# A change to a kernel

A Trainium2 kernel in raw Bass. Each change is traced through the code before it is run; then its result is given, and at the end why.

## The inputs

The reference program's inputs, by name, type and shape:

~~~text
L0_attn_x: float32 [2, 512, 256]
L0_attn_Wq: float32 [256, 256]
L0_attn_Wk: float32 [256, 256]
L0_attn_Wv: float32 [256, 256]
L0_attn_Wo: float32 [256, 256]
L0_ffn_gate_w: float32 [8, 256]
L0_ffn_gate_b: float32 [8]
L0_ffn_bias: float32 [8]
L0_ffn_w1: float32 [8, 176, 256]
L0_ffn_b1: float32 [8, 176]
L0_ffn_w2: float32 [8, 256, 176]
L0_ffn_b2: float32 [8, 256]
L0_c: float32 [2, 256]
L0_wmod: float32 [256, 1536]
L1_attn_wq: float32 [256, 256]
L1_attn_bq: float32 [256]
L1_attn_wk: float32 [256, 256]
L1_attn_bk: float32 [256]
L1_attn_wv: float32 [256, 256]
L1_attn_bv: float32 [256]
L1_attn_wo: float32 [256, 256]
L1_attn_bo: float32 [256]
L1_ffn_norm_w: float32 [256]
L1_ffn_gate_w: float32 [16, 256]
L1_ffn_gate_b: float32 [16]
L1_ffn_w1: float32 [16, 512, 256]
L1_ffn_b1: float32 [16, 512]
L1_ffn_w2: float32 [16, 256, 256]
L1_ffn_b2: float32 [16, 256]
L1_c: float32 [2, 256]
L1_wmod: float32 [256, 1536]
~~~

## The kernel

This version passes the check below. Parts that the changes do not touch are left out, as marked.

~~~python
from contextlib import ExitStack
import concourse.bass as bass
from concourse import mybir
P = 128
D = 256
KD = D // P
B = 2
S = 512
T = B * S
NT = T // P
TB = S // P
H = 16
HD = D // H
HG = 4
NG = B * H // HG
# ... lines 16 to 20 left out
EPS = 1e-5
LN_CLAMP = 0.25
PK = [0, 512, 1024, 896]
PTW = 1280
# ... lines 25 to 28 left out
U32 = mybir.dt.uint32
# ... lines 30 to 32 left out
EXPERTS = [8, 16]
TOPK = [2, 4]
HB = [192, 512]
HK = [96, 128]
HALF = 256
ALPHA = 1.702
LIMIT = 7.0
# ... lines 40 to 45 stand in the diff
POOL_STEADY = 11
# ... lines 47 to 53 stand in the diff
        def sb(name, shape, dt=F32):
            return ctx.enter_context(nc.sbuf_tensor(name, shape, dt))
        def sem(name):
            return ctx.enter_context(nc.semaphore(name))
        def sems(name, n=2):
            return [sem(f"{name}{i}") for i in range(n)]
        x = sb("x", [P, NT, D])
        big = sb("big", [P, BIG_W])
        ptm = sb("ptm", [P, 2 * HG * PTW])
        tok = sb("tok", [P, NT, D])
        feat = sb("feat", [P, KD, T])
        modbc = sb("modbc", [P, B, 4, D])
# ... lines 66 to 69 left out
        wqkv = sb("wqkv", [P, KD, 3 * D])
        wo = sb("wo", [P, KD, D])
        ctxden = sb("ctxden", [P, 2, S])
        consts = sb("consts", [P, CONST_W])
# ... lines 74 to 78 left out
        modcol = sb("modcol", [P, 2, 4, B])
        rows = sb("rows", [P, 3, D])
        qkb = sb("qkb", [P, 4])
        qkb4 = sb("qkb4", [P, 4])
        gbias = sb("gbias", [P, 3, 16])
        gw = sb("gw", [P, 2, KD, 16])
        stats = sb("stats", [P, NT, 6])
        mv = sb("mv", [P, NT, 2])
        rstd = sb("rstd", [P, NT])
        vareps = sb("vareps", [P, NT])
        neghalf = sb("neghalf", [P, NT])
        sumsq = sb("sumsq", [P, NT])
# ... lines 91 to 94 left out
        tmp = sb("tmp", [P, 2, D])
        parts_flat = parts[:, :, :, :, :].rearrange("p a b c d -> p (a b c d)")
        bfull = parts_flat[0:16, 0:2 * BROW[1]].bitcast(F32)
        bparts = parts_flat[0:16, 2 * BROW[1]:5 * BROW[1]].rearrange("p (r c) -> p r c", r=3)
        logit = sb("logit", [P, NT, 16])
        top8 = sb("top8", [P, NT, 8])
        idx8 = sb("idx8", [P, NT, 8], U32)
        idf = sb("idf", [P, NT, 4])
        feat_flat = feat[:, :, :].rearrange("p k t -> p (k t)")
# ... lines 104 to 106 left out
        gate = sb("gate", [P, NT, 4])
        gexp = sb("gexp", [P, NT, 4])
        gsum = sb("gsum", [P, NT])
        grec = sb("grec", [P, NT])
# ... lines 111 to 113 left out
        slot = sb("slot", [P, NT * 16])
        slotf = sb("slotf", [P, NT * 4])
# ... lines 116 to 124 stand in the diff
        te = sb("te", [1, 48], I32)
        half = BIG_W // 2
# ... lines 127 to 135 left out
        xt = ptm[:, o:o + 4 * D].rearrange("p (r c) -> p r c", r=4)
# ... lines 137 to 147 left out
        gb_ = qkf[:, :, D:2 * D]
        gs_ = ctxden[:, :, 0:D]
# ... lines 150 to 155 stand in the diff
        iota_e = consts[:, P:P + 16]
        c128 = consts[:, P + 16:P + 24]
        lower = consts[:, P + 24:P + 280].rearrange("p (a b) -> p a b", a=16)
        iota_t = consts[:, P + 280:P + 328]
        iota_p = consts[:, P + 328:2 * P + 328]
        left = consts[:, 2 * P + 328:2 * P + 328 + NT]
        lane = consts[:, 2 * P + 328 + NT:2 * P + 329 + NT]
# ... lines 163 to 168 left out
        ps = [bank[0][:, 0:512], bank[0][:, 512:1024], bank[1][:, 0:512], bank[1][:, 512:1024]]
# ... lines 170 to 176 left out
        ld_wo = sems("ld_wo")
        ld_small = sem("ld_small")
        ld_bias = sems("ld_bias")
        ld_w_lo = sems("ld_w_lo")
        ld_w_hi = sem("ld_w_hi")
        zeroed = sem("zeroed")
        set_up = sem("set_up")
        silu_done = sem("silu_done")
        silb_done = sems("silb_done")
        mod_ps = sems("mod_ps")
        mod_sb = sems("mod_sb")
        qkb_done = sem("qkb_done")
# ... lines 189 to 199 stand in the diff
        parts_ready = sems("parts_ready")
        spread = sems("spread", 4)
        a_ps = sems("a_ps")
        a_max = sems("a_max")
# ... lines 204 to 206 left out
        m_rows = [sems(f"m_rows{l}_") for l in range(2)]
# ... lines 208 to 210 left out
        ctxden_ready = sems("ctxden_ready")
# ... lines 212 to 218 stand in the diff
        gexp_done = sems("gexp_done")
        rank_ps = sems("rank_ps")
        slots_ready = sems("slots_ready")
# ... lines 222 to 228 stand in the diff
        acc_loaded = sems("acc_loaded")
        rms_in = sem("rms_in")
        rms_out = sem("rms_out")
        tok_ready = sems("tok_ready")
# ... lines 233 to 236 left out
        h_read = sem("h_read")
        sig_in = sem("sig_in")
        sig_done = sem("sig_done")
        gu_done = sem("gu_done")
# ... lines 241 to 258 left out
        A_CHUNKS = [(0, 0, 4), (1, 0, 4), (2, 0, 2), (2, 2, 2), (3, 0, 2), (3, 2, 2)]
        NA = len(A_CHUNKS)
# ... lines 261 to 265 left out
        def a_view(c):
            i, _, n = A_CHUNKS[c]
            w = (i + 1) * P
            full = bank[c % 2][:, :]
# ... lines 270 to 275 stand in the diff
            for b in range(B):
# ... lines 277 to 298 left out
        def _(sp):
# ... lines 300 to 325 left out
            for l in range(2):
# ... lines 327 to 338 left out
                else:
                    sp.wait_ge(qkv_ps[0], len(FILLS))
                    nc.sync.dma_start(wqkv[:, :, :], dram["wqkv"][1]).then_inc(ld_wqkv[1], 16)
                    sp.wait_ge(b_ps[0], NB * NG)
                    nc.sync.dma_start(wmods[1], dram["wmod"][1]).then_inc(ld_mod[1], 16)
                sp.wait_ge(bparts_ready[l], 1)
                sp.wait_ge(pv_ps[l], NG)
                for r in range(3):
                    nc.sync.dma_start(
                        brows[r:r + 1, 0:EXPERTS[l] * BROW[l]].rearrange("p (e c) -> p e c", e=EXPERTS[l]),
                        bparts[0:EXPERTS[l], r, 0:BROW[l]]).then_inc(brows_ready[l], 16)
# ... lines 350 to 356 stand in the diff
                for r in range(4):
                    sp.wait_ge(y_summed[r], TILES_BEFORE[l + 1][r])
                for b in range(B):
# ... lines 360 to 363 left out
            for b in range(B):
                sp.wait_ge(x_new[1], b + 1)
                nc.sync.dma_start(out[b * S:(b + 1) * S, :].rearrange("(t p) c -> p t c", p=P),
                                  x[:, b * TB:(b + 1) * TB, :]).then_inc(stored, 16)
            sp.wait_ge(stored, 16 * B)
        @block.gpsimd
        def _(pool):
            nc.gpsimd.memset(zeros[:, :], 0.0).then_inc(set_up, 1)
# ... lines 372 to 391 stand in the diff
                        pool.wait_ge(xT_ps[l], i - 3)
                    nc.gpsimd.tensor_copy(token_in[:, r:r + 1], token[:, bass.ds(i, 1)]).then_inc(token_picked, 1)
                def pick_out(ii, off):
                    i, r, _ = tile_at(ii, off)
                    pool.wait_ge(y_sb[l], i + 1)
                    if not (isinstance(i, int) and i < 2):
                        _, r2, rnd2 = tile_at(ii, off - 2)
                        pool.wait_ge(y_summed[r2], TILES_BEFORE[l][r2] + 16 * rnd2 + 16)
                    nc.gpsimd.tensor_copy(token_out[:, r:r + 1], token[:, bass.ds(i, 1)]).then_inc(sum_picked, 1)
# ... lines 401 to 429 left out
                pool.wait_ge(rows_stored[l], 16 * B)
                pool.wait_ge(slots_ready[l], 1)
# ... lines 432 to 440 left out
        def _(act):
# ... lines 442 to 460 stand in the diff
                if l == 1:
                    act.wait_ge(qkb_done, 1)
                for n, (kind, b, u) in enumerate(FILLS):
# ... lines 464 to 466 left out
                    src = ps[n % 4]
                    if kind == "v":
                        t = b * TB + 2 * u
                        nc.scalar.activation(vaug[:, t:t + 2, :, 0:HD],
                                             src.rearrange("p (t h d) -> p t h d", t=2, h=H), ACT.Copy).then_inc(v_ready[l], 1)
# ... lines 472 to 480 left out
                    nc.scalar.activation(qkf[:, side, :], src, ACT.Identity, scale=scale, bias=bias).then_inc(act_own, 1)
                    nc.scalar.activation(parts[:, side, unit % 2, 0, :], src, ACT.Identity, scale=scale,
                                         bias=bias).then_inc(qkf_ready[l], 1)
                    m += 1
                def move_context(g):
                    act.wait_ge(pv_ps[l], g + 1)
                    if g >= 2:
# ... lines 488 to 493 stand in the diff
                    if not 0 <= g < NG:
                        continue
                    for c, pieces in enumerate(B_CHUNKS):
# ... lines 497 to 500 left out
                        src = ps[4 + c % 2]
                        j, k, _ = pieces[0]
                        if k == 2:
                            dst = pt[:, g % 2, j:j + 2, PK[2]:PK[2] + 256]
                            src = src.rearrange("p (j q) -> p j q", j=2)
# ... lines 506 to 515 stand in the diff
                    if not (isinstance(i, int) and i < 2):
                        act.wait_ge(h_ps[l], i - 1)
                    nc.scalar.activation(xtT[:, off % 2, :, :].rearrange("p k c -> p (k c)"),
                                         ps[off % 2][:, 0:D], ACT.Copy).then_inc(xT_sb[l], 1)
                def act_hid(ii, off):
                    i, _, _ = tile_at(ii, off)
# ... lines 522 to 564 left out
        def _(dve):
            links = [0]
            def count(ins):
                links[0] += 1
                ins.then_inc(dve_own, 1)
            def settle():
                dve.wait_ge(dve_own, links[0])
            def link(ins):
                count(ins)
                settle()
# ... lines 575 to 585 left out
            def modulation(l):
# ... lines 587 to 590 left out
                for b in range(B):
# ... lines 592 to 600 left out
                    for r, (_, dst) in enumerate(gates):
                        count(nc.vector.scalar_tensor_tensor(dst, dst, LN_CLAMP, tmp[:, r, :], ALU.max, ALU.mult))
                    count(nc.vector.tensor_copy(modbc[:, b, 1, :], ps[2 * b][:, D:2 * D]))
# ... lines 604 to 610 stand in the diff
                for t in range(b * TB, (b + 1) * TB):
# ... lines 612 to 623 stand in the diff
                    dve.wait_ge(ld_small, 64)
                    link(nc.vector.tensor_scalar(qkb4[:, 0:2], qkb[:, 0:2], HD ** -0.5, None, ALU.mult))
# ... lines 626 to 633 left out
                for n, (kind, b, u) in enumerate(FILLS):
                    if kind == "v":
                        if l == 1:
# ... lines 637 to 643 left out
                            ins.then_inc(v_ready[l], 1)
# ... lines 645 to 647 left out
                    link(nc.vector.tensor_tensor(rest, qkf[:, side, :], parts[:, side, r, 0, :], ALU.subtract))
                    link(nc.vector.tensor_copy(parts[:, side, r, 1, :], rest))
                    nc.vector.tensor_tensor(parts[:, side, r, 2, :], rest, parts[:, side, r, 1, :],
# ... lines 651 to 656 stand in the diff
                    if c == 0 and g >= 2:
                        dve.wait_ge(m_ready[l], g - 1)
                    nc.vector.tensor_reduce(mx[:, g % 2, :].rearrange("p (j i) -> p j i", j=HG)[:, j0:j0 + n, i], a_view(c), AX.X,
                                            ALU.max).then_inc(a_max[l], 1)
                def split_maxima(g):
                    dve.wait_ge(a_max[l], NA * (g + 1))
                    link(nc.vector.tensor_scalar(mneg[:, g % 2, 0:16], mx[:, g % 2, :], -1.0, None, ALU.mult))
                    nc.vector.scalar_tensor_tensor(mneg[:, g % 2, 16:32], mx[:, g % 2, :], -1.0, mneg[:, g % 2, 0:16],
                                                   ALU.mult, ALU.subtract).then_inc(m_ready[l], 1)
# ... lines 666 to 670 left out
                def context(g):
# ... lines 672 to 676 left out
                    nc.vector.tensor_tensor(
                        tok[:, b * TB:(b + 1) * TB, hg * 64:(hg + 1) * 64].rearrange("p t (j d) -> p t j d", j=HG),
                        view[:, :, :, 0:HD], rd.unsqueeze(3).broadcast_to([P, TB, HG, HD]),
                        ALU.mult).then_inc(ctx_ready[l], 1)
                for s in range(NG + 2):
# ... lines 682 to 690 left out
                    if s < NG:
# ... lines 692 to 755 stand in the diff
                    oh, idf[:, :, 0:K].unsqueeze(3).broadcast_to([P, NT, K, E]),
                    iota_e[:, 0:E].unsqueeze(1).unsqueeze(1).broadcast_to([P, NT, K, E]), ALU.is_equal))
                ch = chosen[:, 0:NT * E].rearrange("p (t e) -> p t e", t=NT)
                with nc.allow_low_precision(reason="zeros and ones"):
                    nc.vector.tensor_reduce(ch, oh.rearrange("p t k e -> p t e k"), AX.X, ALU.add).then_inc(chosen_ready[l], 1)
                gk = gexp[:, :, 0:K]
                nc.vector.tensor_tensor(gk, top8[:, :, 0:K], top8[:, :, 0:1].broadcast_to([P, NT, K]),
                                        ALU.subtract).then_inc(gexp_in[l], 1)
# ... lines 764 to 770 stand in the diff
                                             c128.unsqueeze(1).broadcast_to([P, E, 8]), ALU.is_gt))
                link(nc.vector.tensor_reduce(ntile[:, 0:E], pk, AX.X, ALU.add))
# ... lines 773 to 785 left out
                link(nc.vector.tensor_copy(place[:, 0:NT * K], slot_i[:, 0:NT * K]))
                link(nc.vector.tensor_tensor(first[:, 0:NT * K], slotf[:, 0:NT * K], place[:, 0:NT * K], ALU.subtract))
# ... lines 788 to 808 stand in the diff
                link(nc.vector.tensor_reduce(tef[:, 0:n], pk, AX.X, ALU.add))
# ... lines 810 to 822 stand in the diff
                    if not (isinstance(i, int) and i < 2):
# ... lines 824 to 826 left out
                def dve_hT(ii, off):
                    i, _, _ = tile_at(ii, off)
# ... lines 829 to 868 left out
                    modulation(1)
# ... lines 870 to 875 stand in the diff
                    nc.vector.tensor_tensor(x[:, rng, :], x[:, rng, :], acc_in[:, 0, rng, :], ALU.add).then_inc(x_new[l], 1)
# ... lines 877 to 880 left out
        def _(pe):
            def modulation(l):
# ... lines 883 to 893 left out
                for b in range(B):
                    for h in range(2):
                        for k in range(KD):
                            last = nc.tensor.matmul(ps[2 * b + h], silb[:, k, b, :],
                                                    wmod[:, k, (h + 1) * 512:(h + 2) * 512],
                                                    start=(k == 0), stop=(k == KD - 1))
# ... lines 900 to 924 stand in the diff
                            for k in range(KD):
                                last = nc.tensor.matmul(ps[n % 4][:, half_t * D:(half_t + 1) * D],
                                                        feat[:, k, t * P:(t + 1) * P], wqkv[:, k, 2 * D:3 * D],
                                                        start=(k == 0), stop=(k == KD - 1))
                    else:
                        lo = (0 if kind == "q" else D) + u * P
                        for k in range(KD):
                            last = nc.tensor.matmul(ps[n % 4], wqkv[:, k, lo:lo + P], feat[:, k, b * S:(b + 1) * S],
                                                    start=(k == 0), stop=(k == KD - 1))
                    last.then_inc(qkv_ps[l], 1)
# ... lines 935 to 982 left out
                def turn_context(g):
# ... lines 984 to 986 left out
                    else:
                        pe.wait_ge(ctx_ready[l], g)
                    for i in range(TB):
                        last = nc.tensor.transpose(ps[7][:, i * P:(i + 1) * P], ctxden[:, g % 2, i * P:(i + 1) * P], ident)
                    last.then_inc(c_tr[l], 1)
                for s in range(NG + 2):
                    if s < NG:
                        scores_by_query(s, 0)
# ... lines 995 to 1000 stand in the diff
                        scores_by_query(s, 2)
                    if 0 <= s - 2 < NG:
                        turn_context(s - 2)
                    for c in range(NB):
                        if 0 <= s - 1 < NG:
# ... lines 1006 to 1030 stand in the diff
                    m = NT - 1 - t
                    nc.tensor.matmul(ps[7][:, (t + 1) * E:NT * E].rearrange("p (m e) -> p m e", m=m), ones_b[:, :],
                                     chosen[:, t * E:(t + 1) * E].unsqueeze(1).broadcast_to([P, m, E]),
                                     start=False, stop=(t == NT - 2))
                for t in range(NT):
                    last = nc.tensor.matmul(ps[5][:, 0:E], ones_b[:, :], chosen[:, t * E:(t + 1) * E],
# ... lines 1037 to 1046 stand in the diff
                def pe_x(ii, off):
                    i, r, rnd = tile_at(ii, off)
# ... lines 1049 to 1051 left out
                    for k in range(KD):
                        last = nc.tensor.transpose(ps[off % 2][:, k * P:(k + 1) * P], xt[:, r, k * P:(k + 1) * P], ident)
                    last.then_inc(xT_ps[l], 1)
# ... lines 1055 to 1120 left out
    rows = np.zeros((e, 2 * HK[l], d), w2.dtype)
    rows[:, :w2.shape[2]] = w2.transpose(0, 2, 1)
    rows = rows.reshape(e, 2, HK[l], d).transpose(2, 0, 1, 3).reshape(HK[l], e, 2 * d)
# ... lines 1124 to 1134 left out
def kernel(**inputs):
# ... lines 1136 to 1141 left out
    consts = np.zeros((P, CONST_W), np.float32)
    consts[:, 0:P] = np.eye(P)
# ... lines 1144 to 1150 stand in the diff
    row, col = np.arange(P)[:, None], np.arange(P)[None, :]
    constb = np.concatenate([np.eye(P), np.where(col > row, BIG_NEG, 0.0), row < col], 1).astype(np.float32)
# ... lines 1153 to 1188 left out
~~~

## The check

Each version is built for the chip and then run in the instruction-level simulator with its race detector on. The run must end, and the outputs must be finite and agree with the reference within bounds. A version can fail by a data race, a semaphore race, a deadlock, NaN or inf, wrong values, a read of memory that it has not written, or a refusal by the build. The simulator fills memory that was never written with NaN and refuses most reads of bytes that still belong to an earlier tile. The race detector takes semaphore waits and drains, with what follows from them, as order. Queue order serves between TensorE's matmuls and transposes, except in the row-tile case below; on another engine it does not order a compute instruction's write after an earlier compute instruction's read, whatever the distance. It also counts as data races, when nothing orders them, two engines on one PSUM bank and 32-partition quadrant, reads included; two matmuls from different row tiles of one tiling mode into one bank and quadrant; and two Pool instructions in which different Q7 cores both read or both write the same 16 partitions, the cores being counted from each operand's start partition. A wait on an engine's compute instruction covers its earlier compute instructions. Most reads of SBUF or PSUM bytes last written under another tensor's name are refused, padding included.

## Change 1, to the kernel above

~~~diff
--- before.py
+++ after.py
@@ -40,6 +40,7 @@
 SLOTS_T = [(T * k - e) // P + e for e, k in zip(EXPERTS, TOPK)]
 WROW = [2 * HB[l] + 2 * D for l in range(2)]
 BROW = [HB[l] + D for l in range(2)]
+TURNS = KD * B
 UNROLL = 4
 STEADY = 7
 LAG = 7
@@ -47,7 +48,7 @@
 TILES_BEFORE = [[16 * sum(len(range(r, n, 4)) for n in SLOTS_T[:l]) for r in range(4)] for l in range(3)]
 TILES_TO = [0, SLOTS_T[0]]
 CONST_W = P + 16 + 8 + 256 + 48 + P + NT + 1
-MT = 48
+MT = [24, 48]
 BIG_W = 16 * WROW[1]
 def build_kernel(nc, dram, out):
     with ExitStack() as ctx:
@@ -116,9 +117,9 @@
         place = sb("place", [P, NT * 4])
         first = sb("first", [P, NT * 4])
         slot_i = sb("slot_i", [P, NT * 4], I32)
-        token_f = sb("token_f", [P, MT])
-        token = sb("token", [P, MT], U32)
-        weight = sb("weight", [P, MT])
+        token_f = sb("token_f", [P, MT[1]])
+        token = sb("token", [P, MT[1]], U32)
+        weight = sb("weight", [P, MT[1]])
         token_in = sb("token_in", [P, 4], U32)
         token_out = sb("token_out", [P, 4], U32)
         tef = sb("tef", [1, 48])
@@ -150,6 +151,14 @@
         gu_ = ctxden[:, :, D:2 * D]
         at_place = ptm[:, 6144:6144 + 4096]
         at_tile = parts[:, :, :, :, :].rearrange("p a b c d -> p (a b c d)").bitcast(F32)
+        normed = [wqkv[:, :, :].rearrange("p k c -> p (k c)")[:, 0:TB * D].rearrange("p (t c) -> p t c", t=TB),
+                  ptm[:, 6144:6144 + TB * D].rearrange("p (t c) -> p t c", t=TB)]
+        def mixture_input(l, b):
+            return tok[:, b * TB:(b + 1) * TB, :] if l == 0 else normed[b]
+        def in_tile(l, t):
+            n = TOPK[l] * MT[l]
+            room = ctxden[:, 0:2, :].rearrange("p a c -> p (a c)") if t < TB else feat_flat[:, 1280:2048]
+            return room[:, t % TB * n:(t % TB + 1) * n].rearrange("p (n c) -> p n c", n=TOPK[l])
         acc_in = ptm[:, 0:2 * NT * D].rearrange("p (a t c) -> p a t c", a=2, t=NT)
         gb_next = ctxden[:, :, 0:D]
         ident = consts[:, 0:P]
@@ -189,11 +198,11 @@
         dve_own = sem("dve_own")
         pool_own = sem("pool_own")
         act_own = sem("act_own")
-        var_ready = [sems(f"var_ready{l}_") for l in range(2)]
-        rstd_ready = [sems(f"rstd_ready{l}_") for l in range(2)]
-        xhat_ready = [sems(f"xhat_ready{l}_") for l in range(2)]
-        tr_ps = [sems(f"tr_ps{l}_", 3) for l in range(2)]
-        feat_ready = [sems(f"feat_ready{l}_", 3) for l in range(2)]
+        var_ready = sems("var_ready")
+        rstd_ready = sems("rstd_ready")
+        xhat_ready = sems("xhat_ready")
+        tr_ps = sems("tr_ps")
+        feat_ready = sems("feat_ready")
         qkv_ps = sems("qkv_ps")
         qkf_ready = sems("qkf_ready")
         v_ready = sems("v_ready")
@@ -212,7 +221,9 @@
         c_tr = sems("c_tr")
         ctx_ready = sems("ctx_ready")
         wo_ps = sems("wo_ps")
-        wo_added = sems("wo_added")
+        wo_read = sems("wo_read")
+        bo_added = sem("bo_added")
+        h_added = sem("h_added")
         gate_ps = sems("gate_ps")
         chosen_ready = sems("chosen_ready")
         gexp_in = sems("gexp_in")
@@ -222,7 +233,10 @@
         bparts_ready = sems("bparts_ready")
         brows_ready = sems("brows_ready")
         rows_stored = sems("rows_stored")
+        gate_ready = sems("gate_ready")
         tile_of = sems("tile_of")
+        place_of = sems("place_of")
+        tile_weighed = sems("tile_weighed")
         token_picked = sem("token_picked")
         sum_picked = sem("sum_picked")
         placed_ps = sems("placed_ps")
@@ -270,6 +284,9 @@
             if n == 4:
                 return full[:, 0:4 * w].rearrange("p (j w) -> p j w", j=4)
             return full.rearrange("p (j w) -> p j w", j=2)[:, :, 0:w]
+        gate_bank = [ps[6], ps[0]]
+        def turned(which, n):
+            return ps[n % 2] if which == 1 else ps[4 + n % 2]
         def tile_at(ii, off):
             return 4 * ii + off, off % 4, ii + off // 4
         def qkv_fills():
@@ -350,7 +367,7 @@
                 for b in range(B):
                     sp.wait_ge(tok_ready[l], b + 1)
                     nc.sync.dma_start(xs[l][b * S:(b + 1) * S, :].rearrange("(t p) c -> p t c", p=P),
-                                      tok[:, b * TB:(b + 1) * TB, :]).then_inc(rows_stored[l], 16)
+                                      mixture_input(l, b)).then_inc(rows_stored[l], 16)
                 if l == 0:
                     sp.wait_ge(wo_ps[0], NT // 2)
                     nc.sync.dma_start(wo[:, :, :], dram["wo"][1]).then_inc(ld_wo[1], 16)
@@ -372,20 +389,40 @@
             nc.gpsimd.memset(neghalf[:, :], -0.5).then_inc(pool_own, 1)
             pool.wait_ge(pool_own, 1)
             def inverse_root(l, which, b):
-                pool.wait_ge(var_ready[l][which], b + 1)
+                pool.wait_ge(var_ready[l], B * which + b + 1)
                 c = slice(b * TB, (b + 1) * TB)
-                nc.gpsimd.tensor_tensor(rstd[:, c], vareps[:, c], neghalf[:, c], ALU.pow).then_inc(rstd_ready[l][which], 1)
+                nc.gpsimd.tensor_tensor(rstd[:, c], vareps[:, c], neghalf[:, c], ALU.pow).then_inc(rstd_ready[l], 1)
             for l in range(2):
                 inverse_root(l, 0, 0)
                 inverse_root(l, 0, 1)
                 spread_unit(pool, nc.gpsimd, l, 2)
                 spread_unit(pool, nc.gpsimd, l, 3)
+                if l == 1:
+                    pool.wait_ge(ld_small, 64)
+                    pool.wait_ge(mod_sb[1], 1 + B)
+                    pool.wait_ge(xhat_ready[1], NT)
+                    nc.gpsimd.tensor_tensor(tmp[:, :, :], modbc[:, :, 0, :], rows[:, 1, :].unsqueeze(1).broadcast_to([P, B, D]),
+                                            ALU.mult).then_inc(pool_own, 1)
+                    pool.wait_ge(pool_own, 2)
+                    for b in range(B):
+                        ins = nc.gpsimd.tensor_tensor(x[:, b * TB:(b + 1) * TB, :], x[:, b * TB:(b + 1) * TB, :],
+                                                      tmp[:, b, :].unsqueeze(1).broadcast_to([P, TB, D]), ALU.add)
+                    ins.then_inc(bo_added, 1)
                 for b in range(B):
                     inverse_root(l, 1, b)
                     if l == 1:
                         c = slice(b * TB, (b + 1) * TB)
                         pool.wait_ge(rms_in, b + 1)
                         nc.gpsimd.tensor_tensor(rstd[:, c], vareps[:, c], neghalf[:, c], ALU.pow).then_inc(rms_out, 1)
+                if l == 1:
+                    pool.wait_ge(tok_ready[1], B)
+                    for b in range(B):
+                        rng = slice(b * TB, (b + 1) * TB)
+                        nc.gpsimd.tensor_tensor(tok[:, rng, :], tok[:, rng, :],
+                                                modbc[:, b, 3, :].unsqueeze(1).broadcast_to([P, TB, D]),
+                                                ALU.mult).then_inc(pool_own, 1)
+                        pool.wait_ge(pool_own, 3 + b)
+                        nc.gpsimd.tensor_tensor(x[:, rng, :], x[:, rng, :], tok[:, rng, :], ALU.add).then_inc(h_added, 1)
                 def pick_in(ii, off):
                     i, r, _ = tile_at(ii, off)
                     if not (isinstance(i, int) and i < 4):
@@ -442,19 +479,19 @@
             act.wait_ge(ld_const, 48)
             nc.scalar.activation(silc[:, :, :, :].rearrange("p l k b -> p (l k b)"),
                                  cT[:, :, :, :].rearrange("p l k b -> p (l k b)"), ACT.Silu).then_inc(silu_done, 1)
-            def move_transposed(l, which):
-                for b in range(B):
+            def move_transposed(l, which, batches=range(B)):
+                for b in batches:
                     for k in range(KD):
                         n = KD * b + k
                         if which == 0:
                             act.wait_ge(mod_sb[l], 1)
-                        act.wait_ge(tr_ps[l][which], n + 1)
-                        dst, src = feat[:, k, b * S:(b + 1) * S], ps[4 + n % 2]
+                        act.wait_ge(tr_ps[l], TURNS * which + n + 1)
+                        dst, src = feat[:, k, b * S:(b + 1) * S], turned(which, n)
                         if which == 0:
                             nc.scalar.activation(dst, src, ACT.Identity, scale=modcol[:, l, 2 + k, b:b + 1],
-                                                 bias=modcol[:, l, k, b:b + 1]).then_inc(feat_ready[l][which], 1)
+                                                 bias=modcol[:, l, k, b:b + 1]).then_inc(feat_ready[l], 1)
                         else:
-                            nc.scalar.activation(dst, src, ACT.Copy).then_inc(feat_ready[l][which], 1)
+                            nc.scalar.activation(dst, src, ACT.Copy).then_inc(feat_ready[l], 1)
             for l in range(2):
                 move_transposed(l, 0)
                 m = 0
@@ -488,6 +525,8 @@
                         act.wait_ge(c_tr[l], g - 1)
                     nc.scalar.activation(ctxden[:, g % 2, :], ps[6], ACT.Copy).then_inc(ctxden_ready[l], 1)
                 for s in range(NG + 2):
+                    if s == NG:
+                        move_transposed(l, 1, [0])
                     if 0 <= s - 2 < NG:
                         move_context(s - 2)
                     g = s - 1
@@ -506,10 +545,22 @@
                         else:
                             dst = pt[:, g % 2, j, PK[k]:PK[k] + 512]
                         nc.scalar.activation(dst, src, ACT.Exp).then_inc(b_exp[l], 1)
-                move_transposed(l, 1)
+                move_transposed(l, 1, [1])
                 move_transposed(l, 2)
                 act.wait_ge(gexp_in[l], 1)
                 nc.scalar.activation(gexp[:, :, 0:TOPK[l]], gexp[:, :, 0:TOPK[l]], ACT.Exp).then_inc(gexp_done[l], 1)
+                K = TOPK[l]
+                act.wait_ge(gate_ready[l], 1)
+                act.wait_ge(brows_ready[l], 48)
+                for t in range(NT):
+                    act.wait_ge(tile_of[l], t + 1)
+                    v = at_tile[:, 0:NT * K * 2 * MT[l]].rearrange("p (n a c) -> p n a c", n=NT * K, a=2)
+                    nc.scalar.activation(v[:, t * K:(t + 1) * K, 0, :], in_tile(l, t), ACT.Copy,
+                                         scale=left[:, t:t + 1])
+                    for k in range(K):
+                        n = t * K + k
+                        ins = nc.scalar.activation(v[:, n, 1, :], in_tile(l, t)[:, k, :], ACT.Copy, scale=gate[:, t, k:k + 1])
+                    ins.then_inc(tile_weighed[l], 1)
                 def act_x(ii, off):
                     i, _, _ = tile_at(ii, off)
                     act.wait_ge(xT_ps[l], i + 1)
@@ -604,7 +655,7 @@
                     count(nc.vector.tensor_scalar(modbc[:, b, 2, :], ps[2 * b + 1][:, 0:D], 1.0, None, ALU.add))
                     settle()
                     dve.sem_inc(mod_sb[l], 1)
-            def normalise(l, which, b):
+            def statistics(l, which, b):
                 for t in range(b * TB, (b + 1) * TB):
                     count(nc.vector.bn_stats(stats[:, t, :], x[:, t, :]))
                 settle()
@@ -612,12 +663,14 @@
                     count(nc.vector.bn_aggr(mv[:, t, :], stats[:, t, :]))
                 settle()
                 c = slice(b * TB, (b + 1) * TB)
-                nc.vector.tensor_scalar(vareps[:, c], mv[:, c, 1], EPS, None, ALU.add).then_inc(var_ready[l][which], 1)
-                dve.wait_ge(rstd_ready[l][which], b + 1)
+                nc.vector.tensor_scalar(vareps[:, c], mv[:, c, 1], EPS, None, ALU.add).then_inc(var_ready[l], 1)
+            def normalise(l, which, b):
+                statistics(l, which, b)
+                dve.wait_ge(rstd_ready[l], B * which + b + 1)
                 for t in range(b * TB, (b + 1) * TB):
                     nc.vector.tensor_scalar(tok[:, t, :], x[:, t, :], mv[:, t, 0:1], rstd[:, t:t + 1],
-                                            ALU.subtract, ALU.mult).then_inc(xhat_ready[l][which], 1)
-                dve.wait_ge(xhat_ready[l][which], (b + 1) * TB)
+                                            ALU.subtract, ALU.mult).then_inc(xhat_ready[l], 1)
+                dve.wait_ge(xhat_ready[l], (b + 1) * TB)
             spread_silu(0)
             for l in range(2):
                 if l == 1:
@@ -651,6 +704,52 @@
                                             ALU.subtract).then_inc(parts_ready[l], 1)
                     dve.wait_ge(parts_ready[l], m + 1)
                     m += 1
+                def split_biases():
+                    dve.wait_ge(ld_bias[l], 16)
+                    bf = bfull[0:EXPERTS[l], 0:BROW[l]]
+                    bp = [bparts[0:EXPERTS[l], r, 0:BROW[l]] for r in range(3)]
+                    link(nc.vector.tensor_copy(bp[0], bf))
+                    link(nc.vector.tensor_tensor(bf, bf, bp[0], ALU.subtract))
+                    link(nc.vector.tensor_copy(bp[1], bf))
+                    nc.vector.tensor_tensor(bp[2], bf, bp[1], ALU.subtract).then_inc(bparts_ready[l], 1)
+                def residual(b):
+                    if l == 1:
+                        dve.wait_ge(bo_added, 1)
+                    for m in range(2):
+                        dve.wait_ge(wo_ps[l], 2 * b + m + 1)
+                        src = ps[2 + m].rearrange("p (t c) -> p t c", t=2)
+                        t = b * TB + 2 * m
+                        ga = modbc[:, b, 0, :].unsqueeze(1).broadcast_to([P, 2, D])
+                        nc.vector.tensor_tensor(tmp[:, :, :], src, ga, ALU.mult).then_inc(wo_read[l], 1)
+                        dve.wait_ge(wo_read[l], 2 * b + m + 1)
+                        link(nc.vector.tensor_tensor(x[:, t:t + 2, :], x[:, t:t + 2, :], tmp[:, :, :], ALU.add))
+                def second_norm(b):
+                    dve.wait_ge(tr_ps[l], TURNS * 1 + KD * (b + 1))
+                    statistics(l, 1, b)
+                    batch = range(b * TB, (b + 1) * TB)
+                    rng = slice(b * TB, (b + 1) * TB)
+                    for t in batch:
+                        count(nc.vector.scalar_tensor_tensor(tok[:, t, :], x[:, t, :], mv[:, t, 0:1], modbc[:, b, 2, :],
+                                                             ALU.subtract, ALU.mult))
+                    dve.wait_ge(rstd_ready[l], B + b + 1)
+                    settle()
+                    for t in batch:
+                        count(nc.vector.scalar_tensor_tensor(tok[:, t, :], tok[:, t, :], rstd[:, t:t + 1],
+                                                             modbc[:, b, 1, :], ALU.mult, ALU.add))
+                    settle()
+                    if l == 1:
+                        for t in batch:
+                            count(nc.vector.tensor_tensor_reduce(normed[b][:, t % TB, :], tok[:, t, :], tok[:, t, :], 1.0, 0.0,
+                                                                 ALU.mult, ALU.add, sumsq[:, t:t + 1]))
+                        settle()
+                        nc.vector.tensor_scalar(vareps[:, rng], sumsq[:, rng], 1.0 / D, EPS, ALU.mult,
+                                                ALU.add).then_inc(rms_in, 1)
+                        dve.wait_ge(rms_out, b + 1)
+                        for t in batch:
+                            count(nc.vector.scalar_tensor_tensor(normed[b][:, t % TB, :], tok[:, t, :], rstd[:, t:t + 1],
+                                                                 rows[:, 2, :], ALU.mult, ALU.mult))
+                        settle()
+                    dve.sem_inc(tok_ready[l], 1)
                 def maxima(g, c):
                     dve.wait_ge(a_ps[l], NA * g + c + 1)
                     i, j0, n = A_CHUNKS[c]
@@ -692,64 +791,30 @@
                         for c in range(3, NA):
                             maxima(s, c)
                         split_maxima(s)
-                dve.wait_ge(ld_bias[l], 16)
-                bf = bfull[0:EXPERTS[l], 0:BROW[l]]
-                bp = [bparts[0:EXPERTS[l], r, 0:BROW[l]] for r in range(3)]
-                link(nc.vector.tensor_copy(bp[0], bf))
-                link(nc.vector.tensor_tensor(bf, bf, bp[0], ALU.subtract))
-                link(nc.vector.tensor_copy(bp[1], bf))
-                nc.vector.tensor_tensor(bp[2], bf, bp[1], ALU.subtract).then_inc(bparts_ready[l], 1)
-                for m in range(NT // 2):
-                    b = m // 2
-                    dve.wait_ge(wo_ps[l], m + 1)
-                    src = ps[m].rearrange("p (t c) -> p t c", t=2)
-                    ga = modbc[:, b, 0, :].unsqueeze(1).broadcast_to([P, 2, D])
-                    if l == 1:
-                        link(nc.vector.tensor_tensor(tmp[:, :, :], src, rows[:, 1, :].unsqueeze(1).broadcast_to([P, 2, D]), ALU.add))
-                        src = tmp[:, :, :]
-                    link(nc.vector.tensor_tensor(tmp[:, :, :], src, ga, ALU.mult))
-                    link(nc.vector.tensor_tensor(x[:, 2 * m:2 * m + 2, :], x[:, 2 * m:2 * m + 2, :], tmp[:, :, :], ALU.add))
-                for b in range(B):
-                    dve.wait_ge(tr_ps[l][1], KD * (b + 1))
-                    normalise(l, 1, b)
-                    rng = slice(b * TB, (b + 1) * TB)
-                    wide = [P, TB, D]
-                    link(nc.vector.tensor_tensor(tok[:, rng, :], tok[:, rng, :],
-                                                 modbc[:, b, 2, :].unsqueeze(1).broadcast_to(wide), ALU.mult))
-                    link(nc.vector.tensor_tensor(tok[:, rng, :], tok[:, rng, :],
-                                                 modbc[:, b, 1, :].unsqueeze(1).broadcast_to(wide), ALU.add))
-                    if l == 1:
-                        t4 = xt
-                        link(nc.vector.tensor_tensor(t4, tok[:, rng, :],
-                                                     modbc[:, b, 3, :].unsqueeze(1).broadcast_to(wide), ALU.mult))
-                        link(nc.vector.tensor_tensor(x[:, rng, :], x[:, rng, :], t4, ALU.add))
-                        for t in range(b * TB, (b + 1) * TB):
-                            count(nc.vector.tensor_tensor_reduce(t4[:, t % TB, :], tok[:, t, :], tok[:, t, :], 1.0, 0.0,
-                                                                 ALU.mult, ALU.add, sumsq[:, t:t + 1]))
-                        settle()
-                        nc.vector.tensor_scalar(vareps[:, rng], sumsq[:, rng], 1.0 / D, EPS, ALU.mult,
-                                                ALU.add).then_inc(rms_in, 1)
-                        dve.wait_ge(rms_out, b + 1)
-                        for t in range(b * TB, (b + 1) * TB):
-                            count(nc.vector.scalar_tensor_tensor(tok[:, t, :], tok[:, t, :], rstd[:, t:t + 1],
-                                                                 rows[:, 2, :], ALU.mult, ALU.mult))
-                        settle()
-                    dve.sem_inc(tok_ready[l], 1)
+                    if s == NG:
+                        split_biases()
+                        residual(0)
+                        second_norm(0)
+                residual(1)
+                second_norm(1)
                 E, K = EXPERTS[l], TOPK[l]
-                dve.wait_ge(gate_ps[l], 1)
-                lg = logit[:, :, 0:E]
                 if l == 0:
                     dve.wait_ge(ld_small, 64)
-                src = ps[6][:, 0:NT * 16].rearrange("p (t e) -> p t e", t=NT)[:, :, 0:E]
-                link(nc.vector.tensor_tensor(lg, src, gbias[:, l, 0:E].unsqueeze(1).broadcast_to([P, NT, E]), ALU.add))
-                if l == 0:
-                    link(nc.vector.tensor_tensor(lg, lg, gbias[:, 2, 0:E].unsqueeze(1).broadcast_to([P, NT, E]), ALU.add))
-                for t in range(NT):
-                    count(nc.vector.max(top8[:, t, :], logit[:, t, 0:E]))
-                settle()
-                for t in range(NT):
-                    count(nc.vector.max_index(idx8[:, t, :], top8[:, t, :], logit[:, t, 0:E]))
-                settle()
+                for b in range(B):
+                    dve.wait_ge(gate_ps[l], b + 1)
+                    rng = slice(b * TB, (b + 1) * TB)
+                    src = gate_bank[b][:, 0:NT * 16].rearrange("p (t e) -> p t e", t=NT)[:, rng, 0:E]
+                    link(nc.vector.tensor_tensor(logit[:, rng, 0:E], src,
+                                                 gbias[:, l, 0:E].unsqueeze(1).broadcast_to([P, TB, E]), ALU.add))
+                    if l == 0:
+                        link(nc.vector.tensor_tensor(logit[:, rng, 0:E], logit[:, rng, 0:E],
+                                                     gbias[:, 2, 0:E].unsqueeze(1).broadcast_to([P, TB, E]), ALU.add))
+                    for t in range(b * TB, (b + 1) * TB):
+                        count(nc.vector.max(top8[:, t, :], logit[:, t, 0:E]))
+                    settle()
+                    for t in range(b * TB, (b + 1) * TB):
+                        count(nc.vector.max_index(idx8[:, t, :], top8[:, t, :], logit[:, t, 0:E]))
+                    settle()
                 link(nc.vector.tensor_copy(idf[:, :, 0:K], idx8[:, :, 0:K]))
                 oh = onehot[:, 0:NT * K * E].rearrange("p (t k e) -> p t k e", t=NT, k=K)
                 link(nc.vector.tensor_tensor(
@@ -764,7 +829,8 @@
                 dve.wait_ge(gexp_done[l], 1)
                 link(nc.vector.tensor_reduce(gsum[:, :], gk, AX.X, ALU.add))
                 link(nc.vector.reciprocal(grec[:, :], gsum[:, :]))
-                link(nc.vector.tensor_tensor(gate[:, :, 0:K], gk, grec[:, :].unsqueeze(2).broadcast_to([P, NT, K]), ALU.mult))
+                nc.vector.tensor_tensor(gate[:, :, 0:K], gk, grec[:, :].unsqueeze(2).broadcast_to([P, NT, K]),
+                                        ALU.mult).then_inc(gate_ready[l], 1)
                 dve.wait_ge(rank_ps[l], 1)
                 pk = picked[:, 0:E * 8].rearrange("p (e c) -> p e c", e=E)
                 link(nc.vector.tensor_tensor(pk, ps[5][:, 0:E].unsqueeze(2).broadcast_to([P, E, 8]),
@@ -788,21 +854,18 @@
                 link(nc.vector.tensor_scalar(first[:, 0:NT * K], first[:, 0:NT * K], 1.0 / P, None, ALU.mult))
                 n = SLOTS_T[l]
                 dve.wait_ge(brows_ready[l], 48)
+                if l == 1:
+                    dve.wait_ge(rows_stored[1], 16 * B)
+                    dve.wait_ge(tr_ps[1], TURNS * 2 + KD * B)
                 at_p = at_place[:, 0:NT * K * P].rearrange("p (n c) -> p n c", n=NT * K)
-                at_t = at_tile[:, 0:NT * K * 2 * MT].rearrange("p (n a c) -> p n a c", n=NT * K, a=2)
                 for t in range(NT):
                     c = slice(t * K, (t + 1) * K)
-                    count(nc.vector.tensor_tensor(
-                        at_t[:, c, 1, :], first[:, c].unsqueeze(2).broadcast_to([P, K, MT]),
-                        iota_t.unsqueeze(1).broadcast_to([P, K, MT]), ALU.is_equal))
-                    count(nc.vector.tensor_tensor(
+                    nc.vector.tensor_tensor(
+                        in_tile(l, t), first[:, c].unsqueeze(2).broadcast_to([P, K, MT[l]]),
+                        iota_t[:, 0:MT[l]].unsqueeze(1).broadcast_to([P, K, MT[l]]), ALU.is_equal).then_inc(tile_of[l], 1)
+                    nc.vector.tensor_tensor(
                         at_p[:, c, :], place[:, c].unsqueeze(2).broadcast_to([P, K, P]),
-                        iota_p.unsqueeze(1).broadcast_to([P, K, P]), ALU.is_equal))
-                    settle()
-                    link(nc.vector.tensor_scalar(at_t[:, c, 0, :], at_t[:, c, 1, :], left[:, t:t + 1], None, ALU.mult))
-                    nc.vector.tensor_tensor(at_t[:, c, 1, :], at_t[:, c, 1, :],
-                                            gate[:, t, 0:K].unsqueeze(2).broadcast_to([P, K, MT]),
-                                            ALU.mult).then_inc(tile_of[l], 1)
+                        iota_p.unsqueeze(1).broadcast_to([P, K, P]), ALU.is_equal).then_inc(place_of[l], 1)
                 pk = picked[0:1, 0:n * E].rearrange("p (t e) -> p t e", t=n)
                 link(nc.vector.tensor_tensor(pk, iota_t[0:1, 0:n].unsqueeze(2).broadcast_to([1, n, E]),
                                              incl[0:1, 0:E].unsqueeze(1).broadcast_to([1, n, E]), ALU.is_ge))
@@ -810,13 +873,16 @@
                 link(nc.vector.tensor_scalar(tef[:, 0:n], tef[:, 0:n], float(E - 1), None, ALU.min))
                 link(nc.vector.tensor_copy(te[:, 0:n], tef[:, 0:n]))
                 dve.wait_ge(placed_ps[l], 1)
-                sums = ps[4][:, 0:2 * MT].rearrange("p (a c) -> p a c", a=2)
-                link(nc.vector.tensor_copy(weight[:, :], sums[:, 1, :]))
-                link(nc.vector.tensor_scalar(token_f[:, :], sums[:, 0, :], 0.0, lane[:, 0:1], ALU.is_equal, ALU.mult))
-                link(nc.vector.tensor_tensor(token_f[:, :], token_f[:, :], sums[:, 0, :], ALU.subtract))
-                nc.vector.tensor_scalar(token[:, :], token_f[:, :], float(T), None, ALU.add).then_inc(slots_ready[l], 1)
+                sums = ps[4][:, 0:2 * MT[l]].rearrange("p (a c) -> p a c", a=2)
+                w = slice(0, MT[l])
+                count(nc.vector.tensor_copy(weight[:, w], sums[:, 1, :]))
+                link(nc.vector.tensor_scalar(token_f[:, w], sums[:, 0, :], 0.0, lane[:, 0:1], ALU.is_equal, ALU.mult))
+                link(nc.vector.tensor_tensor(token_f[:, w], token_f[:, w], sums[:, 0, :], ALU.subtract))
+                nc.vector.tensor_scalar(token[:, w], token_f[:, w], float(T), None, ALU.add).then_inc(slots_ready[l], 1)
                 if l == 0:
                     spread_silu(1)
+                else:
+                    dve.wait_ge(h_added, B)
                 def dve_x(ii, off):
                     i, _, _ = tile_at(ii, off)
                     dve.wait_ge(xT_ps[l], i + 1)
@@ -870,6 +936,8 @@
                 for b in range(B):
                     rng = slice(b * TB, (b + 1) * TB)
                     dve.wait_ge(acc_loaded[b], 32 * (l + 1))
+                    if l == 1:
+                        dve.wait_ge(h_added, b + 1)
                     link(nc.vector.tensor_tensor(acc_in[:, 0, rng, :], acc_in[:, 0, rng, :], acc_in[:, 1, rng, :], ALU.add))
                     link(nc.vector.tensor_tensor(acc_in[:, 0, rng, :], acc_in[:, 0, rng, :],
                                                  modbc[:, b, 3, :].unsqueeze(1).broadcast_to([P, TB, D]), ALU.mult))
@@ -900,25 +968,41 @@
                 last.then_inc(mod_ps[l], 1)
             def turn(l, which, ready, count):
                 for b in range(B):
-                    pe.wait_ge(ready, count * (b + 1))
-                    for k in range(KD):
-                        n = KD * b + k
-                        if n >= 2:
-                            pe.wait_ge(feat_ready[l][which], n - 1)
-                        for i in range(TB):
-                            last = nc.tensor.transpose(ps[4 + n % 2][:, i * P:(i + 1) * P],
-                                                       tok[:, b * TB + i, k * P:(k + 1) * P], ident)
-                        last.then_inc(tr_ps[l][which], 1)
+                    turn_batch(l, which, b, ready, count)
+            def turn_batch(l, which, b, ready, count):
+                src = mixture_input(l, b) if which == 2 else tok[:, b * TB:(b + 1) * TB, :]
+                pe.wait_ge(ready, count * (b + 1))
+                for k in range(KD):
+                    n = KD * b + k
+                    if n >= 2:
+                        pe.wait_ge(feat_ready[l], TURNS * which + n - 1)
+                    for i in range(TB):
+                        last = nc.tensor.transpose(turned(which, n)[:, i * P:(i + 1) * P],
+                                                   src[:, i, k * P:(k + 1) * P], ident)
+                    last.then_inc(tr_ps[l], 1)
+            def project(l, b):
+                pe.wait_ge(ld_wo[l], 16)
+                pe.wait_ge(feat_ready[l], TURNS * 1 + KD * (b + 1))
+                for m in range(2):
+                    if b == 1:
+                        pe.wait_ge(wo_read[l], m + 1)
+                    for half_t in range(2):
+                        t = b * TB + 2 * m + half_t
+                        for k in range(KD):
+                            last = nc.tensor.matmul(ps[2 + m][:, half_t * D:(half_t + 1) * D],
+                                                    feat[:, k, t * P:(t + 1) * P], wo[:, k, :],
+                                                    start=(k == 0), stop=(k == KD - 1))
+                    last.then_inc(wo_ps[l], 1)
             pe.wait_ge(ld_const, 48)
             for l in range(2):
                 modulation(l)
-                turn(l, 0, xhat_ready[l][0], TB)
+                turn(l, 0, xhat_ready[l], TB)
                 pe.wait_ge(ld_wqkv[l], 16)
                 pe.wait_ge(mod_sb[l], 1 + B)
                 for n, (kind, b, u) in enumerate(FILLS):
                     if n >= 4:
                         wait_fill_read(pe, l, n - 4)
-                    pe.wait_ge(feat_ready[l][0], KD * (b + 1))
+                    pe.wait_ge(feat_ready[l], KD * (b + 1))
                     if kind == "v":
                         for half_t in range(2):
                             t = b * TB + 2 * u + half_t
@@ -995,6 +1079,9 @@
                         scores_by_query(s, 1)
                     if 0 <= s - 1 < NG:
                         turn_maxima(s - 1)
+                    if s == NG:
+                        pe.wait_ge(a_max[l], NA * NG)
+                        turn_batch(l, 1, 0, ctx_ready[l], NG // B)
                     if 0 <= s - 2 < NG:
                         weigh_values(s - 2)
                     if s < NG:
@@ -1006,25 +1093,20 @@
                             scores_by_key(s - 1, c)
                         if s < NG and c in (1, 4, 7):
                             scores_by_query(s, 3 + c // 3)
-                turn(l, 1, ctx_ready[l], NG // B)
-                pe.wait_ge(ld_wo[l], 16)
-                for m in range(NT // 2):
-                    pe.wait_ge(feat_ready[l][1], KD * (m // 2 + 1))
-                    for half_t in range(2):
-                        t = 2 * m + half_t
+                        if s == NG and c == 4:
+                            project(l, 0)
+                turn_batch(l, 1, 1, ctx_ready[l], NG // B)
+                project(l, 1)
+                E, K = EXPERTS[l], TOPK[l]
+                pe.wait_ge(ld_small, 64)
+                for b in range(B):
+                    turn_batch(l, 2, b, tok_ready[l], 1)
+                    pe.wait_ge(feat_ready[l], TURNS * 2 + KD * (b + 1))
+                    for t in range(b * TB, (b + 1) * TB):
                         for k in range(KD):
-                            last = nc.tensor.matmul(ps[m][:, half_t * D:(half_t + 1) * D], feat[:, k, t * P:(t + 1) * P],
-                                                    wo[:, k, :], start=(k == 0), stop=(k == KD - 1))
-                    last.then_inc(wo_ps[l], 1)
-                E, K = EXPERTS[l], TOPK[l]
-                turn(l, 2, tok_ready[l], 1)
-                pe.wait_ge(ld_small, 64)
-                for t in range(NT):
-                    pe.wait_ge(feat_ready[l][2], KD * (t // TB + 1))
-                    for k in range(KD):
-                        last = nc.tensor.matmul(ps[6][:, t * 16:t * 16 + E], feat[:, k, t * P:(t + 1) * P],
-                                                gw[:, l, k, 0:E], start=(k == 0), stop=(k == KD - 1))
-                last.then_inc(gate_ps[l], 1)
+                            last = nc.tensor.matmul(gate_bank[b][:, t * 16:t * 16 + E], feat[:, k, t * P:(t + 1) * P],
+                                                    gw[:, l, k, 0:E], start=(k == 0), stop=(k == KD - 1))
+                    last.then_inc(gate_ps[l], 1)
                 pe.wait_ge(chosen_ready[l], 1)
                 nc.tensor.matmul(ps[7][:, 0:NT * E], before_b, chosen[:, 0:NT * E], start=True, stop=False)
                 for t in range(NT - 1):
@@ -1037,10 +1119,11 @@
                                             start=(t == 0), stop=(t == NT - 1))
                 last.then_inc(rank_ps[l], 1)
                 for t in range(NT):
-                    pe.wait_ge(tile_of[l], t + 1)
+                    pe.wait_ge(place_of[l], t + 1)
+                    pe.wait_ge(tile_weighed[l], t + 1)
                     for n in range(t * K, (t + 1) * K):
-                        last = nc.tensor.matmul(ps[4][:, 0:2 * MT], at_place[:, n * P:(n + 1) * P],
-                                                at_tile[:, n * 2 * MT:(n + 1) * 2 * MT],
+                        last = nc.tensor.matmul(ps[4][:, 0:2 * MT[l]], at_place[:, n * P:(n + 1) * P],
+                                                at_tile[:, n * 2 * MT[l]:(n + 1) * 2 * MT[l]],
                                                 start=(n == 0), stop=(n == NT * K - 1))
                 last.then_inc(placed_ps[l], 1)
                 h_free = hid_ready[l] if l == 0 else h_read
@@ -1144,7 +1227,7 @@
     consts[:, P:P + 16] = np.arange(16)
     consts[:, P + 16:P + 24] = np.arange(8) * P
     consts[:, P + 24:P + 280] = np.tril(np.ones((16, 16)), -1).reshape(-1)
-    consts[:, P + 280:P + 328] = np.arange(MT)
+    consts[:, P + 280:P + 328] = np.arange(MT[1])
     consts[:, P + 328:2 * P + 328] = np.arange(P)
     consts[:, 2 * P + 328:2 * P + 328 + NT] = T - np.arange(T).reshape(NT, P).T
     consts[:, 2 * P + 328 + NT] = np.arange(P)
~~~

### Trace

1. Hunks in diff order.
 - `TURNS = KD * B` = 4. `MT` becomes [24, 48]; `token_f`, `token`, `weight` keep 48 columns.
 - New views: `normed[0]` in `wqkv`, `normed[1]` in `ptm` 6144:7168, `in_tile` in `ctxden` or `feat_flat` 1280:2048.
 - `var_ready`, `rstd_ready`, `xhat_ready`, `tr_ps`, `feat_ready` become one semaphore per layer. New: `wo_read`, `bo_added`, `h_added`, `gate_ready`, `place_of`, `tile_weighed`.
 - `turned` puts turn 1 in `ps[0]`/`ps[1]`; `gate_bank` is `ps[6]`, `ps[0]`.
 - SP stores `mixture_input`.
 - Pool adds the output bias into `x` and later `tok * modbc` (layer 1).
 - ACT moves batch 0 at `s == NG` and weighs the tile matrix.
 - DVE: `statistics`, `split_biases`, `residual`, `second_norm`, gate per batch, `in_tile`, `MT[l]`.
 - PE: `turn_batch`, `project` in `ps[2]`/`ps[3]`, gate per batch, new waits before the placing matmuls.

2. Merged counts. Per layer `tr_ps` gets 4 + 4 + 4. Turn 1, batch 0 raises it to 5, 6; ACT waits `TURNS * which + n + 1` = 5, 6; `second_norm(0)` waits 4 + 2 = 6. Batch 1: 7, 8, and DVE waits 8. Turn 2: 9 to 12, and DVE's layer-1 wait is 8 + 4 = 12. `feat_ready`: PE at n = 2 waits 4 + 1 = 5, the move of n = 0, which frees `ps[0]`. `var_ready` goes 1, 2 for the first norm and 3, 4 for the second; Pool and DVE both use `B * which + b + 1`. `xhat_ready` is raised only by the first norm, 8 in all, and Pool's wait is NT = 8. The counts close.

3. Is there a cycle at `s == NG` = 8? PE runs `turn_maxima(7)`, waits `a_max` 48 and `ctx_ready` 4, turns n = 0, 1, then `weigh_values(6)`. ACT takes `move_transposed(l, 1, [0])` before `move_context(6)`; it needs only `tr_ps` 6, raised before `weigh_values(6)`. DVE's maxima for group 7 and context 3 belong to steps before 8. `project(l, 0)` at c = 4 waits `feat_ready` 6, already issued by ACT. DVE then waits `wo_ps` 1 and 2 in `residual(0)`; PE needs nothing from that before issuing them. In step 9 the printed wait of `turn_context(7)` is `ctx_ready` 7, given by `context(6)`. `split_biases` waits `ld_bias`; the SP lines that load it are left out. The printed SP wait on `pv_ps` comes after the wait on `bparts_ready`. No cycle appears in printed lines.

4. PSUM banks. Turn 1 in `ps[0]`/`ps[1]` and `project` in `ps[2]`/`ps[3]` replace the query scores; `pe.wait_ge(a_max[l], NA * NG)` closes every DVE read there. The bank of `turn_maxima` is in left-out lines. `project(l, 1)` rewrites `ps[2 + m]` after `wo_read` m + 1, which the multiply reading that bank raises. Gate batch 0 in `ps[6]`: PE's `turn_context(7)` followed ACT's copy from it. Gate batch 1 in `ps[0]`: ACT's copy of n = 2 is inside `feat_ready` 8, waited in `project(l, 1)`. DVE reads `ps[6]` while PE writes `ps[4]`, `ps[5]`, `ps[0]`: separate banks. The rank sum in `ps[5]` follows the wait for `feat_ready` 12.

5. Bias added by Pool, layer 1. `tmp` was last used by DVE in `modulation(1)`, settled before `mod_sb` reaches 3. Pool writes `tmp`, raising `pool_own` to 2, and waits 2; the Trainium skill says consecutive Pool instructions are no barrier between Q7 cores, and here the wait is present anyway. Printed increments give exactly 1 before this. All operands start at partition 0 in SBUF. `x` is rewritten after `xhat_ready` 8, so the first norm has read it. DVE enters `residual` only after `bo_added` 1, raised by the last add, so `tmp` and `x` are free. Value: x + bo·ga + wo·ga equals the former x + (wo + bo)·ga.

6. Second norm. `tok` batch 0 is overwritten after `tr_ps` 6, so PE has read it. `(x - mean) * modbc2`, then after `rstd_ready` B + b + 1 and `settle()`, `* rstd + modbc1`: the same function. In layer 1 the squares go to `normed[b]`, then `settle()`, then the final values into the same bytes. `rstd` is rewritten by Pool after `rms_in`, which follows that settle. `normed[0]` overlies `wqkv`, whose fill matmuls precede all scores; its only printed reload is layer 1's own weights. `normed[1]` overlies `ptm` 6144:7168; `tr_ps` 8 follows PE's last `weigh_values`. Both readers, turn 2 and SP, wait `tok_ready`.

7. Does `at_place` overwrite `normed[1]` early? It starts at the same column 6144. DVE in layer 1 waits `rows_stored` 32 and `tr_ps` 12 first, so the DMA and the transposes have finished. Closed by those two waits.

8. Pool's `h` update. It waits `tok_ready[1]` 2, so DVE has finished with `tok` and `x`, and PE's turn-1 reads are covered by DVE's earlier wait. `pool_own` goes to 3, wait 3; then 4, wait 4, between product and add. DVE waits `h_added` 2 before the mixture and b + 1 before the last sum. Pool's own gather comes later in its stream, and nothing Pool waits for here depends on it.

9. `in_tile` sizes. Layer 0: 2 × 24 = 48 columns per t, 192 for four. Layer 1: 4 × 48 = 192, 768 for four; `ctxden` offers 1024, and 1280 + 768 = 2048 is the end of `feat_flat`. Gate matmuls read `feat` until `gate_ps` 2, which DVE waited. `ctxden` was read by PE until `c_tr` 8, waited by `context(7)`. The bounds of `onehot` and `picked` are left out; their largest sizes, 512 and 47 × 16 = 752, sum to 1264, which could lie below 1280.

10. ACT's weighing. It waits `gate_ready` 1, `brows_ready` 48 (three DMAs of 16), and `tile_of` t + 1. Layer 1 fills 32 × 96 = 3072 fp32 columns of `at_tile`; the parts store is read through the same tensor name. Its last copy per t raises `tile_weighed`, and PE waits that and `place_of`. A `[P,1]` scale is an operand the Trainium skill gives for ACTIVATE. The Copy form's handling in the builder is not shown; nothing printed forbids it. `left * onehot` is exact. DVE's later writes to `ctxden` follow `placed_ps`, which PE raises after `tile_weighed` 8.

11. Is `MT[0]` = 24 enough? Layer 0 has (2048 − 8)//128 + 8 = 23 tiles; layer 1 (4096 − 16)//128 + 16 = 47. `iota_t[:, 0:MT[l]]` covers both, and `ps[4]` gets 48 or 96 columns. The slices of `weight` and `token` are written across 24 columns, past the 23 needed.

12. Removed waits. The old `link` on `gate` becomes `gate_ready`, and only ACT reads `gate`. The first norm still waits `xhat_ready`. `wo` reload waits `wo_ps[0]` 4, still reached by two increments per batch. `wo_added` has no printed user.

13. Weighing. No fault is met in the printed code. The riskiest new access is `normed[1]` against `at_place` in `ptm`, closed by `dve.wait_ge(rows_stored[1], 16 * B)` with `dve.wait_ge(tr_ps[1], TURNS * 2 + KD * B)`. Remaining doubt lies in left-out aliases and the Copy scale. The forecast is that the version passes.

Verdict before the run: it passes the check (chance of passing: 80 in 100).

### Result

The version passed the check.

## Why change 1 passed

A near version failed with a data race:

~~~text
RaceCondition: Single-core race (core 0)
WRITE(ptm) without proper synchronization with prior op READ(ptm) which is PE instruction #1819, but this WRITE is only synchronized with PE instructions through #1794.
Prior Instruction I-6067 :  PE Matmult out=[dt.float32@bank4_set+256:[[512, 32], [1, 256]]] in=[dt.float32@ptm_set+6144:[[10240, 128], [1, 256]], dt.float32@big_set+23936:[[24576, 128], [1, 32]]] start_tensor_calc=False stop_tensor_calc=False tile_size=(128, 32) tile_position=(0, 0) 
[cut]
~~~

From that version to this one (the hunks that bear on the fault; 5 others are left out):

~~~diff
--- before.py
+++ after.py
@@ -152,9 +152,12 @@
         at_place = ptm[:, 6144:6144 + 4096]
         at_tile = parts[:, :, :, :, :].rearrange("p a b c d -> p (a b c d)").bitcast(F32)
-        normed = ptm[:, 6144:6144 + NT * D].rearrange("p (t c) -> p t c", t=NT)
-        def in_tile(l):
-            n = NT * TOPK[l]
-            room = ctxden[:, 0, :] if l == 0 else wqkv[:, :, :].rearrange("p k c -> p (k c)")
-            return room[:, 0:n * MT[l]].rearrange("p (n c) -> p n c", n=n)
+        normed = [wqkv[:, :, :].rearrange("p k c -> p (k c)")[:, 0:TB * D].rearrange("p (t c) -> p t c", t=TB),
+                  ptm[:, 6144:6144 + TB * D].rearrange("p (t c) -> p t c", t=TB)]
+        def mixture_input(l, b):
+            return tok[:, b * TB:(b + 1) * TB, :] if l == 0 else normed[b]
+        def in_tile(l, t):
+            n = TOPK[l] * MT[l]
+            room = ctxden[:, 0:2, :].rearrange("p a c -> p (a c)") if t < TB else feat_flat[:, 1280:2048]
+            return room[:, t % TB * n:(t % TB + 1) * n].rearrange("p (n c) -> p n c", n=TOPK[l])
         acc_in = ptm[:, 0:2 * NT * D].rearrange("p (a t c) -> p a t c", a=2, t=NT)
         gb_next = ctxden[:, :, 0:D]
@@ -737,5 +740,5 @@
                     if l == 1:
                         for t in batch:
-                            count(nc.vector.tensor_tensor_reduce(normed[:, t, :], tok[:, t, :], tok[:, t, :], 1.0, 0.0,
+                            count(nc.vector.tensor_tensor_reduce(normed[b][:, t % TB, :], tok[:, t, :], tok[:, t, :], 1.0, 0.0,
                                                                  ALU.mult, ALU.add, sumsq[:, t:t + 1]))
                         settle()
@@ -744,5 +747,5 @@
                         dve.wait_ge(rms_out, b + 1)
                         for t in batch:
-                            count(nc.vector.scalar_tensor_tensor(normed[:, t, :], tok[:, t, :], rstd[:, t:t + 1],
+                            count(nc.vector.scalar_tensor_tensor(normed[b][:, t % TB, :], tok[:, t, :], rstd[:, t:t + 1],
                                                                  rows[:, 2, :], ALU.mult, ALU.mult))
                         settle()
~~~

The most exposed place is layer 1's `second_norm(0)`. DVE runs it at `s == NG` with no wait that covers PE's `weigh_values(7)`, which PE issues one step later. Group 7 has g % 2 = 1, so its weights likely fill `ptm` columns 5120 to 10239.

The near version put every normalised row in `ptm[:, 6144:6144 + NT * D]`, so batch 0 took 6144 to 7167. Its message shows a PE Matmult reading `ptm_set+6144`, 256 columns wide. That matches 5120 + `PK[2]` = 6144, and it is exactly the t = 0 row. The write, likely the `tensor_tensor_reduce` into `normed[:, t, :]`, was ordered only through PE #1794, while the read was #1819. DVE's last waits on PE there were `tr_ps` 6 and `wo_ps` 2, both met before group 7's values are weighed.

The passing version places `normed[0]` in `wqkv`. The fill matmuls reading `wqkv` precede the transposes that raise `tr_ps` to 6, so that wait orders the write. Only `normed[1]` stays in `ptm`, and `dve.wait_ge(tr_ps[l], TURNS * 1 + KD * (b + 1))` is 8 for it. PE reaches 8 only after the whole step loop.

The deciding rule comes from the checker's text and message: a write after another engine's read needs a wait that covers that read.

The trace in hindsight. The forecast was right. Step 6 decided it: `normed[0]` over `wqkv` after the fills, and "`tr_ps` 8 follows PE's last `weigh_values`" for `normed[1]`. The near run confirms the second line's value, since batch 0 there had only 6. Step 13 ranked `normed[1]` against `at_place` as riskiest; the access that broke nearby was batch 0 against group 7's weights.



Step 9 rested on left-out lines for the bounds of `onehot` and `picked` ("could lie below 1280") and for `context(7)` waiting `c_tr` 8. Step 4 relied on the unprinted wait of `turn_context`, and step 10 left the Copy scale open. The pass settles these for the checker, not for a chip.

To carry over. When work of one batch is moved ahead of another group's last reads, check that each scratch buffer it writes is not still being read by that group, and that the wait's count covers the last reader rather than only the batch's own inputs.
